# Final phase: first level chunks prepared during the masked maximum search, search scratch moved onto idle output buffers, products split by chunk

A Trainium2 kernel in raw Bass, reviewed for correctness before it was run.

## The reference

~~~python
import numpy as np
import jax
import jax.numpy as jnp
def _softmax(x, axis=-1):
    return jax.nn.softmax(x, axis=axis)
def _gelu(x):
    return jax.nn.gelu(x, approximate=True)
def _silu(x):
    return jax.nn.silu(x)
def _sigmoid(x):
    return jax.nn.sigmoid(x)
def _layernorm(x, axis=-1, eps=1e-05):
    m = jnp.mean(x, axis=axis, keepdims=True)
    v = jnp.var(x, axis=axis, keepdims=True)
    return (x - m) / jnp.sqrt(v + eps)
def _scatter_add(tgt, idx, src, axis=0):
    return tgt.at[idx].add(src)
def _segment_sum(src, seg, n):
    return jax.ops.segment_sum(src, seg, n)
kernel_name = 'mk_xattn_ffn_d1_seqx_r2_b9cb98'
def setup_inputs(seed: int=0):
    np.random.seed(seed)
    _w = jnp.asarray
    def _rec_inputs():
        import jax
        import jax.numpy as jnp
        _rk = jax.random.key(seed)
        x = 7.22e-05 + 1 * jax.random.normal(jax.random.fold_in(_rk, 1), (16, 512, 512), jnp.float32)
        _lenS = 512 - jax.random.randint(jax.random.fold_in(_rk, 7), (16,), 0, max(1, 512 // 4) + 1, jnp.int32)
        _lenS2 = 120 - jax.random.randint(jax.random.fold_in(_rk, 8), (16,), 0, max(1, 120 // 4) + 1, jnp.int32)
        _ctx_1024P = jax.random.normal(jax.random.fold_in(_rk, 11), (16, 16, 512), jnp.float32)
        _ctx_1024c = jax.random.dirichlet(jax.random.fold_in(_rk, 511), 0.3 * jnp.ones((16,), jnp.float32), (16, 120))
        _ctx_1024t = jnp.einsum('bsk,bkd->bsd', _ctx_1024c, _ctx_1024P)
        _ctx_1024t = _ctx_1024t * jax.lax.rsqrt(jnp.mean(jnp.square(_ctx_1024t)) + 1e-12) * 0.953939
        ctx_1024 = 4.13588e-05 + 0.999923 * (_ctx_1024t + 0.3 * jax.random.normal(jax.random.fold_in(_rk, 611), (16, 120, 512), jnp.float32))
        return (x, ctx_1024)
    x, ctx_1024 = _rec_inputs()
    def _L0_xattn_setup():
        import jax, jax.numpy as jnp
        import numpy as np
        import math
        B, S, D_MODEL, N_HEAD = (4, 1024, 512, 16)
        D_K = D_MODEL // N_HEAD
        ROPE_THETA = 10000.0
        def _rope(x):
            b, h, s, d = x.shape
            inv_freq = ROPE_THETA ** (-jnp.arange(0, d, 2, dtype=jnp.float32) / d)
            ang = jnp.arange(s, dtype=jnp.float32)[:, None] * inv_freq[None, :]
            cos, sin = (jnp.cos(ang), jnp.sin(ang))
            x1, x2 = (x[..., 0::2], x[..., 1::2])
            r1 = x1 * cos - x2 * sin
            r2 = x1 * sin + x2 * cos
            return jnp.stack([r1, r2], axis=-1).reshape(b, h, s, d)
        def _split(x):
            b, s, d = x.shape
            return x.reshape(b, s, N_HEAD, d // N_HEAD).transpose(0, 2, 1, 3)
        key = jax.random.key(seed)
        ks = jax.random.split(key, 7)
        sc = 1.0 / math.sqrt(D_MODEL)
        return {'q': jax.random.normal(ks[0], (B, S, D_MODEL), jnp.float32), 'k': jax.random.normal(ks[1], (B, S, D_MODEL), jnp.float32), 'v': jax.random.normal(ks[2], (B, S, D_MODEL), jnp.float32), 'Wq': jax.random.normal(ks[3], (D_MODEL, D_MODEL), jnp.float32) * sc, 'Wk': jax.random.normal(ks[4], (D_MODEL, D_MODEL), jnp.float32) * sc, 'Wv': jax.random.normal(ks[5], (D_MODEL, D_MODEL), jnp.float32) * sc, 'Wo': jax.random.normal(ks[6], (D_MODEL, D_MODEL), jnp.float32) * sc}
    _L0_xattn_all = _L0_xattn_setup()
    _L0_xattn_in = {k: v for k, v in _L0_xattn_all.items() if k in ('Wq', 'Wk', 'Wv', 'Wo')}
    del _L0_xattn_all
    def _L0_ffn_setup():
        import jax, jax.numpy as jnp
        import numpy as np
        BLOCK = 32
        W_BITS = 4
        ACT_BITS = 16
        def act_qdq(x):
            qmax = 2.0 ** (ACT_BITS - 1) - 1.0
            scale = jnp.maximum(jnp.max(jnp.abs(x)) / qmax, 1e-12)
            return jnp.clip(jnp.round(x / scale), -qmax - 1.0, qmax) * scale
        def fixed_qdq_u16(x):
            scale = 1.0 / 65536.0
            return jnp.clip(jnp.round(x / scale), 0.0, 65535.0) * scale
        def lpbq_dequant(w):
            O, I = w.shape
            qmax = 2.0 ** (W_BITS - 1) - 1.0
            wb = w.reshape(O, I // BLOCK, BLOCK)
            s = jnp.maximum(jnp.max(jnp.abs(wb), axis=-1, keepdims=True) / qmax, 1e-12)
            wq = jnp.clip(jnp.round(wb / s), -qmax - 1.0, qmax) * s
            return wq.reshape(O, I)
        key = jax.random.key(seed)
        k1, k2, k3, k4 = jax.random.split(key, 4)
        B, S, H, I = (2, 2048, 512, 1536)
        x = jax.random.normal(k1, (B, S, H), jnp.float32)
        w_gate = jax.random.normal(k2, (I, H), jnp.float32) * 0.02
        w_up = jax.random.normal(k3, (I, H), jnp.float32) * 0.02
        w_down = jax.random.normal(k4, (H, I), jnp.float32) * 0.02
        return {'x': x, 'w_gate': w_gate, 'w_up': w_up, 'w_down': w_down}
    _L0_ffn_all = _L0_ffn_setup()
    _L0_ffn_in = {k: v for k, v in _L0_ffn_all.items() if k in ('w_gate', 'w_up', 'w_down')}
    del _L0_ffn_all
    return {'x': x, 'ctx_1024': ctx_1024, 'L0_xattn_Wq': _L0_xattn_in['Wq'], 'L0_xattn_Wk': _L0_xattn_in['Wk'], 'L0_xattn_Wv': _L0_xattn_in['Wv'], 'L0_xattn_Wo': _L0_xattn_in['Wo'], 'L0_ffn_w_gate': _L0_ffn_in['w_gate'], 'L0_ffn_w_up': _L0_ffn_in['w_up'], 'L0_ffn_w_down': _L0_ffn_in['w_down']}
def reference(x, ctx_1024, L0_xattn_Wq, L0_xattn_Wk, L0_xattn_Wv, L0_xattn_Wo, L0_ffn_w_gate, L0_ffn_w_up, L0_ffn_w_down):
    import jax
    import jax.numpy as jnp
    def _L0_xattn_ref(q, k, v, Wq, Wk, Wv, Wo):
        import jax, jax.numpy as jnp
        import numpy as np
        import math
        B, S, D_MODEL, N_HEAD = (4, 1024, 512, 16)
        D_K = D_MODEL // N_HEAD
        ROPE_THETA = 10000.0
        def _rope(x):
            b, h, s, d = x.shape
            inv_freq = ROPE_THETA ** (-jnp.arange(0, d, 2, dtype=jnp.float32) / d)
            ang = jnp.arange(s, dtype=jnp.float32)[:, None] * inv_freq[None, :]
            cos, sin = (jnp.cos(ang), jnp.sin(ang))
            x1, x2 = (x[..., 0::2], x[..., 1::2])
            r1 = x1 * cos - x2 * sin
            r2 = x1 * sin + x2 * cos
            return jnp.stack([r1, r2], axis=-1).reshape(b, h, s, d)
        def _split(x):
            b, s, d = x.shape
            return x.reshape(b, s, N_HEAD, d // N_HEAD).transpose(0, 2, 1, 3)
        q = jnp.einsum('bsd,de->bse', q, Wq)
        k = jnp.einsum('bsd,de->bse', k, Wk)
        v = jnp.einsum('bsd,de->bse', v, Wv)
        qh, kh, vh = (_split(q), _split(k), _split(v))
        qh, kh = (_rope(qh), _rope(kh))
        scale = 1.0 / math.sqrt(D_K)
        score = jnp.einsum('bhqd,bhkd->bhqk', qh, kh) * scale
        attn = jax.nn.softmax(score, axis=-1)
        out = jnp.einsum('bhqk,bhkd->bhqd', attn, vh)
        out = out.transpose(0, 2, 1, 3).reshape(q.shape[0], q.shape[1], D_MODEL)
        return jnp.einsum('bsd,de->bse', out, Wo)
    def _L0_ffn_ref(x, w_gate, w_up, w_down):
        import jax, jax.numpy as jnp
        import numpy as np
        BLOCK = 32
        W_BITS = 4
        ACT_BITS = 16
        def act_qdq(x):
            qmax = 2.0 ** (ACT_BITS - 1) - 1.0
            scale = jnp.maximum(jnp.max(jnp.abs(x)) / qmax, 1e-12)
            return jnp.clip(jnp.round(x / scale), -qmax - 1.0, qmax) * scale
        def fixed_qdq_u16(x):
            scale = 1.0 / 65536.0
            return jnp.clip(jnp.round(x / scale), 0.0, 65535.0) * scale
        def lpbq_dequant(w):
            O, I = w.shape
            qmax = 2.0 ** (W_BITS - 1) - 1.0
            wb = w.reshape(O, I // BLOCK, BLOCK)
            s = jnp.maximum(jnp.max(jnp.abs(wb), axis=-1, keepdims=True) / qmax, 1e-12)
            wq = jnp.clip(jnp.round(wb / s), -qmax - 1.0, qmax) * s
            return wq.reshape(O, I)
        x = act_qdq(x)
        up = act_qdq(x @ lpbq_dequant(w_up).T)
        gate = act_qdq(x @ lpbq_dequant(w_gate).T)
        sig = fixed_qdq_u16(jax.nn.sigmoid(gate))
        gate = act_qdq(gate * sig)
        o = act_qdq(gate * up)
        return o @ lpbq_dequant(w_down).T
    x = x + _L0_xattn_ref(_layernorm(x, axis=-1), ctx_1024, ctx_1024, L0_xattn_Wq, L0_xattn_Wk, L0_xattn_Wv, L0_xattn_Wo)
    x = x + _L0_ffn_ref(_layernorm(x, axis=-1), L0_ffn_w_gate, L0_ffn_w_up, L0_ffn_w_down)
    return x
_drawn_inputs = setup_inputs
def setup_inputs(seed=0):
    import zlib
    import numpy as np
    out = dict(_drawn_inputs(seed))
    spreads = {}
    factors = {}
    for name, (base, spread) in spreads.items():
        noise = np.random.default_rng([zlib.crc32(name.encode()), seed]).standard_normal(out[name].shape)
        drawn = base * np.exp(spread * noise) if base else spread * noise
        out[name] = jnp.asarray(drawn.astype(out[name].dtype))
    for name, factor in factors.items():
        out[name] = (out[name] * factor).astype(out[name].dtype)
    return out
~~~

## The kernel before

This version passed the check below.

Parts that the change does not touch are left out, as marked.

~~~python
import numpy as np
import concourse.bass as bass
from concourse import mybir
from contextlib import ExitStack
FP32 = mybir.dt.float32
FP16 = mybir.dt.float16
BF16 = mybir.dt.bfloat16
I16 = mybir.dt.int16
I32 = mybir.dt.int32
ALU = mybir.AluOpType
ACT = mybir.ActivationFunctionType
AX = mybir.AxisListType
B, S, D, NH, SK, F = 16, 512, 512, 16, 120, 1536
NO = F // 128
QMAX = 32767.0
QS = 4.0
MS = 64.0
SM_SCALE = 1.0 / (float(np.sqrt(32.0)) * QS * QS)
RS = 1024.0
XS = 1024.0
WTOP = 2340.0
class Queues:
# ... lines 23 to 29 left out
    def wait(self, eng, *tokens):
        for t in tokens:
# ... lines 32 to 34 left out
            if self.seen[eng].get(id(s), 0) < v:
                self.seen[eng][id(s)] = v
                self.q[eng].append(lambda e, s=s, v=v: e.wait_ge(s, v))
    def op(self, eng, fn, *waits, inc=True):
        self.wait(eng, *waits)
        if not inc:
# ... lines 41 to 43 left out
        self.count[eng] += 1
        self.q[eng].append(lambda e: fn(e).then_inc(s, 1))
        return (s, self.count[eng])
    def dma(self, eng, slot, out, in_, *waits):
        self.wait(eng, *waits)
        slot[1] += 16
        s = slot[0]
        self.q[eng].append(lambda e: e.dma_start(out, in_).then_inc(s, 16))
        return (s, slot[1])
class Ring:
    def __init__(self, bufs):
        self.bufs, self.free = list(bufs), [(i, ()) for i in range(len(bufs))]
    def take(self):
# ... lines 57 to 61 left out
def build(nc, x, ctxt, wq, wk, wv, wo, w_gate, w_up, w_down, cosq, sinq, cosk, sink, out, scr):
    x1_d, g_d, gq_d, up_d, xt_d, wt_d, hl_d = scr
    stack = ExitStack()
    with stack:
        def sem(name):
            return stack.enter_context(nc.semaphore(name))
        Q = Queues(nc, sem)
# ... lines 69 to 73 left out
        bank = [stack.enter_context(nc.psum_tensor(f"bank{i}", [128, 512], FP32)) for i in range(8)]
        def sbuf(st, name, shape, dt=FP32):
            return st.enter_context(nc.sbuf_tensor(name, shape, dt))
# ... lines 77 to 101 left out
        all_slots = []
        def mkslots(n):
            r = slots(n)
            all_slots.extend(r)
# ... lines 106 to 111 left out
        def gmax(src, n, col, floor, waits):
            t = op("dve", lambda e: e.tensor_reduce(gm[:, 14:15], src[:, 0:n], AX.X, ALU.max), *waits)
            t = op("pool", lambda e: e.partition_all_reduce(gm[:, 15:16], gm[:, 14:15], 128, bass.bass_isa.ReduceOp.max), t)
            return dve_chain(
                lambda e: e.tensor_scalar(gm[:, col:col + 1], gm[:, 15:16], 1.0 / QMAX, floor, ALU.mult, ALU.max),
                lambda e: e.reciprocal(gm[:, col + 1:col + 2], gm[:, col:col + 1]), first=(t,))
        with ExitStack() as st:
            WQ = sbuf(st, "WQ", [128, 2, 4, 512], FP16)
            WO = sbuf(st, "WO", [128, 2, 4, 512], FP16)
            WKV = sbuf(st, "WKV", [128, 2, 4, 512])
# ... lines 122 to 130 left out
            AH = Ring(AHb)
            AHs = mkslots(2)
            def load_w(src, n):
                i, X, fr = AH.take()
                X = X[:].rearrange("p a k n -> p (a k n)").bitcast(FP32).rearrange("p (k n) -> p k n", k=4)
# ... lines 136 to 171 left out
            XT = Ring([sbuf(st, f"XT{i}", [128, 2, 4, 512], FP16) for i in range(2)])
            QE = Ring([sbuf(st, f"QE{i}", [128, 512]) for i in range(2)])
            QW = Ring([sbuf(st, f"QW{i}", [128, 512]) for i in range(2)])
# ... lines 175 to 177 left out
            HL = Ring([sbuf(st, f"HL{i}", [128, 2, 512], FP16) for i in range(2)])
# ... lines 179 to 183 left out
            V = Ring([sbuf(st, f"V{i}", [128, 512]) for i in range(4)])
            CX = Ring([sbuf(st, f"CX{i}", [128, 512]) for i in range(1)])
            CXs = mkslots(1)
            CT = Ring([sbuf(st, f"CT{i}", [128, 4, SK]) for i in range(1)])
            P = Ring([sbuf(st, f"P{i}", [128, 512]) for i in range(5)])
            A = Ring([sbuf(st, f"A{i}", [128, 512]) for i in range(5)])
            RC = Ring([sbuf(st, f"RC{i}", [128, 512]) for i in range(1)])
            RH = Ring([sbuf(st, f"RH{i}", [128, 2, 512], FP16) for i in range(1)])
            XR = Ring([sbuf(st, f"XR{i}", [128, 512]) for i in range(2)])
# ... lines 193 to 201 left out
            MX = Ring([sbuf(st, f"MX{i}", [128, 4, 16]) for i in range(2)])
            MT = Ring([sbuf(st, f"MT{i}", [16, 512], FP16) for i in range(1)])
            MTs = mkslots(1)
            G = Ring(bank[0:4])
            E = Ring(bank[4:7])
            SB = bank[7]
# ... lines 208 to 323 left out
            def qproj(b, c):
# ... lines 325 to 336 left out
                yield from rope(("q", b, c), qn, qe, te, 512, Q4[b % 2][:], c, 1 + (4 * b + c) % 3, Q4s[b % 2][c], Q4f[b % 2][c], ("q4", b, c))
            def rope(key, qn, qe, te, w, dst, c, di, slot, free, name):
                wn, qw, wf_ = QW.take()
                Q.dma("sp", QWs[wn], qw[0:128:2, 0:w], qe[1:128:2, 0:w], te, *wf_)
# ... lines 341 to 525 left out
            def w_scale(key, u):
# ... lines 527 to 531 left out
                wi_[key] += [sn, s_, t]
            def w_scale2(key, u, step):
                s_, t = wi_[key][4:]
                f = [lambda e: e.tensor_reduce(s_[:, 64:65], s_[:, 16:32], AX.X, ALU.max),
                     lambda e: e.tensor_scalar(u, s_[:, 64:65], 1.0 / WTOP, None, ALU.mult),
                     lambda e: e.reciprocal(s_[:, 65:66], u),
                     lambda e: e.tensor_scalar(s_[:, 48:64], s_[:, 16:32], s_[:, 65:66], None, ALU.mult),
                     lambda e: e.reciprocal(s_[:, 32:48], s_[:, 16:32])][step]
                wi_[key][5] = op("dve", f, t)
            def w_quant(key, s_ap, si_ap, stok, done=None):
                i, wb, wt = wi_[key][:3]
                qn, qb, qf = qi.take()
                t = op("dve", lambda e: e.tensor_tensor(v3(qb[:]), v3(wb[:]), bc(si_ap), ALU.mult), wt, stok, *qf)
                t = op("dve", lambda e: e.tensor_tensor(v3(wb[:]), v3(qb[:]), bc(s_ap), ALU.mult), t)
                qi.give(qn, t)
                if done:
                    done(t)
                yield 0.1
                hn, hb, hf = hl.take()
                th = op("act", lambda e: e.activation(hb[:, 0, :], wb[:], ACT.Copy), t, *hf)
                yield 0.05
                tl = op("pool", lambda e: e.tensor_tensor(hb[:, 1, :], wb[:], hb[:, 0, :], ALU.subtract), th, *hf)
                ldr.give(i, tl)
                wi_[key] = (hn, hb, tl)
            def w_store(key, dst):
                hn, hb, tl = wi_[key]
                pn, pk, pf = G.take()
                pv = pk[:].bitcast(FP16).rearrange("p (a k o) -> p a k o", a=2, k=4)
                for a in range(2):
                    for k in range(4):
                        tp = op("pe", lambda e, a=a, k=k: e.transpose(pv[:, a, k, :], hb[:, a, k * 128:(k + 1) * 128], id16[:]),
                                tl, ids, *pf, inc=(a == 1 and k == 3))
                hl.give(hn, tp)
                yield 0.05
                on, ob, of = so.take()
                te = op("act", lambda e: e.activation(ob[:], pv, ACT.Copy), tp, *of)
                G.give(pn, te)
                so.give(on, Q.dma("sp", sos[on], dst, ob[:], te))
            def d_scale(key, m):
                i, wb, wt = wi_[key]
                d = dsc[:, m, :]
                t = op("dve", lambda e: e.tensor_reduce(d[:, 0:16], v3(wb[:]), AX.X, ALU.max, apply_absolute_value=True), wt)
                ldr.give(i, t)
                t = op("dve", lambda e: e.tensor_scalar(d[:, 16:32], d[:, 0:16], 1.0 / 7.0, 1e-12, ALU.mult, ALU.max), t)
                info["ds", m] = op("dve", lambda e: e.reciprocal(d[:, 0:16], d[:, 16:32]), t)
            def d_all(step):
                if step == 0:
                    t = op("dve", lambda e: e.tensor_reduce(gm[:, 12:13], dsc[:, :, 16:32], AX.XY, ALU.max), info["ds", 11])
                    info["da"] = op("pool", lambda e: e.partition_all_reduce(gm[:, 13:14], gm[:, 12:13], 128, bass.bass_isa.ReduceOp.max), t)
                else:
                    info["da"] = dve_chain(lambda e: e.tensor_scalar(uns[:, 24:25], gm[:, 13:14], 1.0 / WTOP, None, ALU.mult),
                                           lambda e: e.reciprocal(uns[:, 25:26], uns[:, 24:25]), first=(info["da"],))
# ... lines 584 to 587 left out
            def push(n, f):
                seq_[0] += 1
                key = (-n, -seq_[0])
                lo_, hi_ = 0, len(later_)
                while lo_ < hi_:
                    mid = (lo_ + hi_) // 2
                    if later_[mid][0] < key:
                        lo_ = mid + 1
                    else:
                        hi_ = mid
                later_.insert(lo_, (key, f))
            def at(n, f, *args):
                push(n, lambda: f(*args))
            def run(n, g):
                for later in g:
                    push(n + later, lambda: g)
                    return
            at(-1.5, do_split, 0)
            at(0.4, do_split, 1)
# ... lines 607 to 634 left out
            at(34.0, d_all, 1)
            gu = [(w, i) for i in range(NO) for w in (0, 1)]
            seq = [("g", w, i) for w, i in gu] + tiles
            for n_, key in enumerate(seq):
                n = 3 + 1.4 * n_ if n_ < 14 else 32.5 + 1.9 * (n_ - 14)
                if key[0] == "g":
                    _, w, i = key
# ... lines 642 to 646 left out
                    def quant_(key):
                        s_, t = wi_[key][4:]
                        sn = wi_[key][3]
                        yield from w_quant(key, s_[:, 48:64], s_[:, 32:48], t, lambda tt: sc.give(sn, tt))
                    at(n + 1.72, quant_, key)
                    at(n + 2.3, w_store, key, wt_d[w, i])
                else:
                    _, r, c = key
                    m_ = 3 * r + c
# ... lines 656 to 661 left out
            while later_:
                key, f = later_.pop()
                g = f()
                if g is not None:
                    run(-key[0], g)
            tg = gmax(amx, 64, 0, 1e-12, (info["hmax"],))
            barrier()
        tg = op("dve", lambda e: e.tensor_scalar(uns[:, 0:24], uns[:, 0:24], gm[:, 0:1], None, ALU.mult))
        WT0 = sbuf(stack, "WT0", [128, NO, 2, 4, 128], FP16)
        with ExitStack() as st:
            WT = [WT0, sbuf(st, "WT1", [128, NO, 2, 4, 128], FP16)]
            wts = mkslots(2)
            for w in range(2):
                for i in range(NO):
                    tws = Q.dma("sp", wts[w], WT[w][:, i, :, :, :], wt_d[w, i])
            twt = [(wts[w][0], wts[w][1]) for w in range(2)]
            XL = Ring([sbuf(st, f"XL{i}", [128, 4, 512]) for i in range(2)])
            XLs = mkslots(2)
            XI = sbuf(st, "XI", [128, 4, 512], I16)
            XH = Ring([sbuf(st, f"XH{i}", [128, 2, 4, 512], FP16) for i in range(1)])
            xif = [None]
            XB = Ring([sbuf(st, f"XB{i}", [128, 4, 2, 512], FP16) for i in range(2)])
            XBs = mkslots(2)
            XBo = mkslots(2)
            OB = Ring([sbuf(st, f"OB{i}", [128, 4, 512]) for i in range(3)])
            OBs = mkslots(3)
            GL = Ring([sbuf(st, f"GL{i}", [128, 2048]) for i in range(2)])
            GLs = mkslots(2)
            GQ = Ring([sbuf(st, f"GQ{i}", [128, 2048], I16) for i in range(2)])
            SG = Ring([sbuf(st, f"SG{i}", [128, 2048]) for i in range(1)])
            SQ = Ring([sbuf(st, f"SQ{i}", [128, 2048], I32) for i in range(2)])
            GS = Ring([sbuf(st, f"GS{i}", [128, 2048]) for i in range(2)])
            GQs = mkslots(2)
            PR = Ring([sbuf(st, f"PR{i}", [128, 2048]) for i in range(1)])
            PM = Ring(bank[0:5])
            PT = Ring(bank[5:8])
# ... lines 698 to 702 left out
            def quant(i):
                n, xl, tl = blk["l", i]
                for j in range(4):
                    t = op("dve", lambda e, j=j: e.tensor_scalar(xl[:, j, :], xl[:, j, :], mv2[:, 4 * i + j, 0:1], rs2[:, 4 * i + j:4 * i + j + 1],
                                                                 ALU.subtract, ALU.mult), tl, tg)
                t = op("dve", lambda e: e.tensor_scalar(XI[:], xl[:], gm[:, 1:2], None, ALU.mult), t, xif[0])
                XL.give(n, t)
                hn, xh, hf = XH.take()
                th = op("dve", lambda e: e.tensor_copy(xh[:, 0, :, :], XI[:]), t, *hf)
                tl = op("dve", lambda e: e.tensor_tensor(xh[:, 1, :, :], XI[:], xh[:, 0, :, :], ALU.subtract), th, *hf)
                xif[0] = tl
                blk["h", i] = (hn, xh, tl)
            def xtr(i, k):
                hn, xh, th = blk["h", i]
                if k == 0:
                    blk["b", i] = XB.take() + ([],)
                n, xb, fr, done = blk["b", i]
                g, pk, pf = PT.take()
                pv = pk[:].bitcast(FP16).rearrange("p (a j t) -> p a j t", a=2, j=4)
                for a in range(2):
                    for j in range(4):
                        t = op("pe", lambda e, a=a, j=j: e.transpose(pv[:, a, j, :], xh[:, a, j, k * 128:(k + 1) * 128], id16[:]),
                               th, *pf, inc=(a == 1 and j == 3))
                te = op("act", lambda e: e.activation(xb[:, k, :, :].rearrange("p a (j t) -> p a j t", j=4), pv, ACT.Copy), t, *fr)
                PT.give(g, te)
                done.append(te)
                if k == 3:
                    XH.give(hn, t)
                    blk["st", i] = Q.dma("sp", XBo[n], xt_d[i], xb[:], te)
            def mm(w, i, ot):
                n, xb, _, done = blk["b", i]
                g, pk, pf = PM.take()
                Wt = WT[w]
                for k in range(4):
                    for wa, xa in ((0, 0), (0, 1), (1, 0)):
                        last = k == 3 and wa == 1
                        t = op("pe", lambda e, k=k, wa=wa, xa=xa, last=last: e.matmul(
                            pk[:], Wt[:, ot, wa, k, :], xb[:, k, xa, :], start=(k == 0 and wa == 0 and xa == 0), stop=last),
                            *done, twt[w], *pf, inc=last)
                c, r = divmod(ot, 4)
                if r == 0:
                    blk["o", w, i, c] = OB.take()
                on, ob, of = blk["o", w, i, c]
                te = op("act", lambda e: e.activation(ob[:, r, :], pk[:], ACT.Copy, scale=uns[:, 12 * w + ot:12 * w + ot + 1]), t, tg, *of)
                PM.give(g, te)
                if ot == NO - 1:
                    XB.give(n, t, blk.get(("st", i)))
                if r == 3:
                    idx = 3 * i + c
                    tm = op("dve", lambda e: e.tensor_reduce(amx[:, idx:idx + 1], ob[:].rearrange("p a t -> p (a t)"), AX.X, ALU.max,
                                                             apply_absolute_value=True), te)
                    td = Q.dma("sp", OBs[on], (g_d, up_d)[w][i, :, c * 2048:(c + 1) * 2048], ob[:].rearrange("p a t -> p (a t)"), te)
                    blk["am"] = tm
                    if w == 0:
                        OB.give(on, tm, td)
                    else:
                        n_, gs, tgs_ = blk["gs", idx]
                        pn, pr, pf = PR.take()
                        tp = op("pool", lambda e: e.tensor_tensor(pr[:], gs[:], ob[:].rearrange("p a t -> p (a t)"), ALU.mult), te, tgs_, *pf)
                        GS.give(n_, tp, blk["amg"])
                        OB.give(on, tm, td, tp)
                        blk["amp"] = op("dve", lambda e: e.tensor_reduce(amp[:, idx:idx + 1], pr[:], AX.X, ALU.max,
                                                                         apply_absolute_value=True), tp)
                        PR.give(pn, blk["amp"])
            ldx(0)
# ... lines 768 to 771 left out
            for i in range(16):
                for ot in range(NO):
                    if ot == 1 and i + 1 < 16:
                        quant(i + 1)
                        if i + 2 < 16:
                            ldx(i + 2)
                    if ot in (5, 6, 7, 8) and i + 1 < 16:
                        xtr(i + 1, ot - 5)
                    mm(0, i, ot)
            tgate = gmax(amx, 48, 2, 1e-12, (blk["am"],))
            barrier()
            def ldb(i):
# ... lines 784 to 790 left out
            def ga(m):
                n, gl, tl = blk["gl", m]
                a, gq, af = GQ.take()
                t = op("act", lambda e: e.activation(gq[:], gl[:], ACT.Copy, scale=gm[:, 3:4]), tl, tgate, *af)
                GL.give(n, t)
                i, c = divmod(m, 3)
                td = Q.dma("sp", GQs[a], gq_d[i, :, c * 2048:(c + 1) * 2048], gq[:], t)
                s, sg, sf = SG.take()
                ts = op("act", lambda e: e.activation(sg[:], gq[:], ACT.Sigmoid, scale=gm[:, 2:3]), t, *sf)
                n, sq_, qf = SQ.take()
                tq = op("act", lambda e: e.activation(sq_[:], sg[:], ACT.Copy, scale=65536.0), ts, *qf)
                SG.give(s, tq)
                blk["ga", m] = (a, gq, td, n, sq_, tq)
            def gb(m):
                a, gq, td, n, sq_, tq = blk["ga", m]
                g, gs, gf = GS.take()
                t = op("dve", lambda e: e.scalar_tensor_tensor(gs[:], sq_[:], 65535.0, gq[:], ALU.min, ALU.mult), tq, *gf)
                GQ.give(a, t, td)
                SQ.give(n, t)
                blk["gs", m] = (g, gs, t)
                blk["amg"] = op("dve", lambda e: e.tensor_reduce(amg[:, m:m + 1], gs[:], AX.X, ALU.max, apply_absolute_value=True), t)
            wds = mkslots(1)[0]
            for i in range(NO):
                twd = Q.dma("sp", wds, WT0[:, i, :, :, :], wt_d[2, i])
            ldb(0)
            ldg(0)
# ... lines 817 to 820 left out
            for i in range(16):
                for ot in range(NO):
                    if ot == 0 and i + 1 < 16:
                        ldb(i + 1)
                    m = 3 * i + ot // 4
                    if ot % 4 == 0:
                        ga(m)
                        if m + 2 < 48:
                            ldg(m + 2)
                    if ot % 4 == 2:
                        gb(m)
                    mm(1, i, ot)
            tup = gmax(amx, 48, 4, 1e-12, (blk["am"],))
            t = op("dve", lambda e: e.tensor_reduce(gm[:, 14:15], amg[:, 0:48], AX.X, ALU.max), blk["amg"], tup)
            t = op("pool", lambda e: e.partition_all_reduce(gm[:, 15:16], gm[:, 14:15], 128, bass.bass_isa.ReduceOp.max), t)
            tgs = dve_chain(
                lambda e: e.tensor_scalar(gm[:, 6:7], gm[:, 15:16], gm[:, 2:3], 1.0 / QMAX, ALU.mult, ALU.mult),
                lambda e: e.tensor_scalar(gm[:, 6:7], gm[:, 6:7], 1e-12 * 65536.0, None, ALU.max),
                lambda e: e.reciprocal(gm[:, 7:8], gm[:, 6:7]),
                lambda e: e.tensor_scalar(gm[:, 7:8], gm[:, 7:8], gm[:, 2:3], None, ALU.mult), first=(t,))
            tamp = blk["amp"]
            barrier()
        with ExitStack() as st:
            WD = WT0[:].rearrange("p (r c) a k o -> p r c a k o", r=4)
            AL = Ring([sbuf(st, f"AL{i}", [128, 2048], I16) for i in range(3)])
            BL = Ring([sbuf(st, f"BL{i}", [128, 2048]) for i in range(3)])
            ALs, BLs = mkslots(3), mkslots(3)
            AQ = Ring([sbuf(st, f"AQ{i}", [128, 2048], I16) for i in range(2)])
            BQ = Ring([sbuf(st, f"BQ{i}", [128, 2048], I16) for i in range(2)])
            SG = sbuf(st, "SGd", [128, 2048])
            SQ = Ring([sbuf(st, f"SQd{i}", [128, 2048], I32) for i in range(1)])
            GS = Ring([sbuf(st, f"GSd{i}", [128, 2048]) for i in range(1)])
            um, ux = sbuf(st, "um", [128, 48]), sbuf(st, "ux", [128, 50])
            ms, mi = sbuf(st, "ms", [128, 3]), sbuf(st, "mi", [128, 3], I32)
            lo = {}
            def ld(m):
                i, c = divmod(m, 3)
                n, a, fr = AL.take()
                ta = Q.dma("sp", ALs[n], a[:], gq_d[i, :, c * 2048:(c + 1) * 2048], *fr)
                n2, b_, fr = BL.take()
                tb = Q.dma("sp", BLs[n2], b_[:], up_d[i, :, c * 2048:(c + 1) * 2048], *fr)
                lo[m] = (n, a, ta, n2, b_, tb)
            sgf = [None]
            def levels(m):
                n, a, ta, n2, b_, tb = lo[m]
                s_, sq_, sf = SQ.take()
                g_, gs, gf = GS.take()
                an, aq, af = AQ.take()
                bn, bq, bf = BQ.take()
                t = op("act", lambda e: e.activation(SG[:], a[:], ACT.Sigmoid, scale=gm[:, 2:3]), ta, sgf[0])
                t = op("act", lambda e: e.activation(sq_[:], SG[:], ACT.Copy, scale=65536.0), t, *sf)
                sgf[0] = t
                t = op("dve", lambda e: e.scalar_tensor_tensor(gs[:], sq_[:], 65535.0, a[:], ALU.min, ALU.mult), t, *gf)
                AL.give(n, t)
                SQ.give(s_, t)
                t1_ = op("act", lambda e: e.activation(aq[:], gs[:], ACT.Copy, scale=gm[:, 7:8]), t, tgs, *af)
                GS.give(g_, t1_)
                t2_ = op("dve", lambda e: e.tensor_scalar(bq[:], b_[:], gm[:, 5:6], None, ALU.mult), tb, tup, *bf)
                BL.give(n2, t2_)
                lo[m] = (an, aq, t1_, bn, bq, t2_)
            t = op("pool", lambda e: e.partition_all_reduce(um[:], amp[:], 128, bass.bass_isa.ReduceOp.max), tamp)
            t = dve_chain(
                lambda e: e.tensor_scalar(ux[:, 0:48], um[:], gm[:, 7:8], gm[:, 5:6], ALU.mult, ALU.mult),
                lambda e: e.tensor_reduce(ux[:, 48:49], ux[:, 0:48], AX.X, ALU.max),
                lambda e: e.tensor_scalar(ux[:, 49:50], ux[:, 48:49], 1.0 - 2.0 ** -18, 2.0 ** 17, ALU.mult, ALU.subtract),
                lambda e: e.scalar_tensor_tensor(um[:], ux[:, 0:48], ux[:, 49:50], pw[:].rearrange("p a b -> p (a b)"), ALU.is_ge, ALU.mult),
                lambda e: e.tensor_reduce(ms[:], um[:].rearrange("p (a b) -> p a b", a=3), AX.X, ALU.add),
                lambda e: e.tensor_copy(mi[:], ms[:]),
                lambda e: e.memset(amx[:], 0.0), first=(t, tgs, tup, tpw))
            tflag = t
            SGc, SQc, GSc = SG, SQ.bufs[0], GS.bufs[0]
            LA, LB = AL.bufs[2], BL.bufs[2]
            LS = mkslots(1)[0]
            AQc, BQc = AQ.bufs[0], BQ.bufs[0]
            regs = {}
            def load_masks(name):
                def f(e):
                    regs[name] = [e.alloc_register(f"m{name}{k}") for k in range(3)] + [e.alloc_register(f"b{name}")]
                    for k in range(3):
                        e.reg_load(regs[name][k], mi[0:1, k:k + 1])
                return f
            def bit(e, name, m):
                r = regs[name]
                e.reg_alu(r[3], r[m // 16], 1 << (m % 16), ALU.bitwise_and)
                return e.If_ne(r[3], 0)
            for name in ("sp", "act", "dve"):
                op(name, load_masks(name), tflag, inc=False)
            sA, sD = Q.own["act"], Q.own["dve"]
            def look(m):
                i, c = divmod(m, 3)
                LS[1] += 32
                vl, va, vd = LS[1], Q.count["act"], Q.count["dve"]
                Q.count["act"] += 2
                Q.count["dve"] += 5
                def f_sp(e):
                    e.wait_ge(sD, vd)
                    with bit(e, "sp", m):
                        e.dma_start(LA[:], gq_d[i, :, c * 2048:(c + 1) * 2048]).then_inc(LS[0], 16)
                        e.dma_start(LB[:], up_d[i, :, c * 2048:(c + 1) * 2048]).then_inc(LS[0], 16)
                    with e.Else():
                        e.sem_inc(LS[0], 32)
                def f_act(e):
                    with bit(e, "act", m):
                        e.wait_ge(LS[0], vl)
                        e.activation(SGc[:], LA[:], ACT.Sigmoid, scale=gm[:, 2:3]).then_inc(sA, 1)
                        e.wait_ge(sA, va + 1)
                        e.activation(SQc[:], SGc[:], ACT.Copy, scale=65536.0).then_inc(sA, 1)
                        e.wait_ge(sA, va + 2)
                    with e.Else():
                        e.sem_inc(sA, 2)
                def f_dve(e):
                    with bit(e, "dve", m):
                        e.wait_ge(LS[0], vl)
                        e.wait_ge(sA, va + 2)
                        e.scalar_tensor_tensor(GSc[:], SQc[:], 65535.0, LA[:], ALU.min, ALU.mult).then_inc(sD, 1)
                        e.wait_ge(sD, vd + 1)
                        e.tensor_scalar(AQc[:], GSc[:], gm[:, 7:8], None, ALU.mult).then_inc(sD, 1)
                        e.tensor_scalar(BQc[:], LB[:], gm[:, 5:6], None, ALU.mult).then_inc(sD, 1)
                        e.wait_ge(sD, vd + 3)
                        e.tensor_tensor(GSc[:], AQc[:], BQc[:], ALU.mult).then_inc(sD, 1)
                        e.wait_ge(sD, vd + 4)
                        e.tensor_reduce(amx[:, m:m + 1], GSc[:], AX.X, ALU.max, apply_absolute_value=True).then_inc(sD, 1)
                        e.wait_ge(sD, vd + 5)
                    with e.Else():
                        e.sem_inc(sD, 5)
                Q.q["sp"].append(f_sp)
                Q.q["act"].append(f_act)
                Q.q["dve"].append(f_dve)
            for m in range(48):
                look(m)
            t3 = (sD, Q.count["dve"])
            t3a = (sA, Q.count["act"])
            t = op("dve", lambda e: e.tensor_reduce(gm[:, 14:15], amx[:, 0:48], AX.X, ALU.max), t3, t3a)
            t = op("pool", lambda e: e.partition_all_reduce(gm[:, 15:16], gm[:, 14:15], 128, bass.bass_isa.ReduceOp.max), t)
            tk = dve_chain(
                lambda e: e.tensor_scalar(gm[:, 12:13], gm[:, 6:7], gm[:, 4:5], 1.0 / 65536.0, ALU.mult, ALU.mult),
                lambda e: e.tensor_scalar(gm[:, 13:14], gm[:, 15:16], gm[:, 12:13], 1.0 / QMAX, ALU.mult, ALU.mult),
                lambda e: e.tensor_scalar(gm[:, 8:9], gm[:, 13:14], 1e-12, None, ALU.max),
                lambda e: e.reciprocal(gm[:, 9:10], gm[:, 8:9]),
                lambda e: e.tensor_scalar(gm[:, 10:11], gm[:, 12:13], gm[:, 9:10], None, ALU.mult),
                lambda e: e.tensor_scalar(gm[:, 11:12], gm[:, 8:9], uns[:, 24:25], None, ALU.mult), first=(t,))
            OQ = Ring([sbuf(st, f"OQ{i}", [128, 2048], I16) for i in range(2)])
            OH = Ring([sbuf(st, f"OH{i}", [128, 2, NO, 512], FP16) for i in range(2)])
            XR = Ring([sbuf(st, f"XRd{i}", [128, 4, 512]) for i in range(2)])
            XRs = mkslots(2)
            Y = Ring([sbuf(st, f"Y{i}", [128, 4, 512]) for i in range(2)])
            Ys = mkslots(2)
            PM = Ring(bank)
            ob = {}
            def make(m):
                i, c = divmod(m, 3)
                if c == 0:
                    ob[i] = OH.take() + ([],)
                on, oh, of, done = ob[i]
                levels(m)
                an, aq, t1_, bn, bq, t2_ = lo[m]
                qn, oq, qf = OQ.take()
                t = op("dve", lambda e: e.scalar_tensor_tensor(oq[:], aq[:], gm[:, 10:11], bq[:], ALU.mult, ALU.mult), t1_, t2_, tk, *qf)
                AQ.give(an, t)
                BQ.give(bn, t)
                v = lambda a_: oh[:, a_, 4 * c:4 * c + 4, :].rearrange("p a t -> p (a t)")
                th = op("act", lambda e: e.activation(v(0), oq[:], ACT.Copy), t, *of)
                tl = op("dve", lambda e: e.tensor_tensor(v(1), oq[:], v(0), ALU.subtract), th, *of)
                OQ.give(qn, tl)
                done.append(tl)
            sgf[0] = t3
            for r_ in (AL, BL, AQ, BQ, SQ, GS):
                r_.free = [(i, (t3,)) for i in range(len(r_.bufs))]
            for m in range(2):
                ld(m)
            mm_next = [0]
            def step():
                m = mm_next[0]
                mm_next[0] += 1
                if m < 48:
                    if m + 2 < 48:
                        ld(m + 2)
                    make(m)
            for _ in range(3):
                step()
            for i in range(16):
                on, oh, of, done = ob[i]
                xn_, xr, xf = XR.take()
                tx = Q.dma("sp", XRs[xn_], xr[:], x1_d[i], *xf)
                yn, y, yf = Y.take()
                for j in range(4):
                    g, pk, pf = PM.take()
                    for a, wa in ((0, 0), (1, 0), (0, 1)):
                        for ot in range(NO):
                            last = wa == 1 and ot == NO - 1
                            t = op("pe", lambda e, a=a, wa=wa, ot=ot, j=j, pk=pk, oh=oh, last=last: e.matmul(
                                pk[:].rearrange("p (r n) -> p r n", r=4), oh[:, a, ot, j * 128:(j + 1) * 128],
                                WD[:, :, ot // 4, wa, ot % 4, :],
                                start=(a == 0 and wa == 0 and ot == 0), stop=last), *done, twd, *pf, inc=last)
                    ty = op("dve", lambda e, j=j, pk=pk, y=y, xr=xr: e.scalar_tensor_tensor(
                        y[:, j, :], pk[:], gm[:, 11:12], xr[:, j, :], ALU.mult, ALU.add), t, tx, tk, *yf)
                    PM.give(g, ty)
                    if j < 3:
                        step()
                OH.give(on, t)
                XR.give(xn_, ty)
                td = Q.dma("sp", Ys[yn], out[i].rearrange("(p j) d -> p j d", j=4), y[:], ty)
                Y.give(yn, td)
            barrier()
        block = stack.enter_context(nc.Block())
        @block.sync
        def _(e):
            for f in Q.q["sp"]:
                f(e)
        @block.scalar
        def _(e):
            for f in Q.q["act"]:
                f(e)
        @block.vector
        def _(e):
            for f in Q.q["dve"]:
                f(e)
        @block.gpsimd
        def _(e):
            for f in Q.q["pool"]:
                f(e)
        @block.tensor
        def _(e):
            for f in Q.q["pe"]:
                f(e)
_INS = ["x", "ctx_1024", "L0_xattn_Wq", "L0_xattn_Wk", "L0_xattn_Wv", "L0_xattn_Wo",
        "L0_ffn_w_gate", "L0_ffn_w_up", "L0_ffn_w_down"]
def _tables():
    inv = (np.float32(10000.0) ** (-np.arange(0, 32, 2, dtype=np.float32) / np.float32(32))).astype(np.float32)
    pos = np.arange(S, dtype=np.float32)
# ... lines 1051 to 1060 left out
    sk = sin[:SK][:, half].T * sign[:, None] * f
    return [np.ascontiguousarray(a.astype(np.float32)) for a in (cq, sq, ck, sk)]
def kernel(**inputs):
    import concourse.bacc as _bacc
# ... lines 1065 to 1067 left out
    for name in _INS:
        a = np.ascontiguousarray(inputs[name])
        arrays[f"in_{name}"] = a
        args.append(nc.dram_tensor(f"in_{name}", a.shape, mybir.dt.from_np(a.dtype), kind="ExternalInput").ap())
    for n, a in enumerate(_tables()):
        arrays[f"tab_{n}"] = a
        args.append(nc.dram_tensor(f"tab_{n}", a.shape, FP32, kind="ExternalInput").ap())
    args.append(nc.dram_tensor("out_0", (B, S, D), FP32, kind="ExternalOutput").ap())
    scr = [nc.dram_tensor(n, s, d, kind="Internal").ap() for n, s, d in (
        ("x1_s", (B, 128, 4, 512), FP32), ("g_s", (B, 128, NO * 512), FP32), ("gq_s", (B, 128, NO * 512), I16),
        ("up_s", (B, 128, NO * 512), FP32), ("xt_s", (B, 128, 4, 2, 512), FP16), ("wt_s", (3, NO, 128, 2, 4, 128), FP16),
        ("hl_s", (4, 128, 2, 512), FP16))]
    build(nc, *args, scr)
    r = _run(nc, [arrays], core_ids=[0])
    return r.results[0]["out_0"]
~~~

## The change

The last phase used to leave its pipeline idle until the masked search for the global maximum had finished. This version issues the first three loads early and computes the quantised gate and up levels of chunks 0 and 1 before the search. The search scratch moves onto `OH`, `XR` and `Y` buffers that are not yet in use. `levels` is split into `sig`, `gated` and `glev` so that ScalarE and VectorE overlap across chunks. The down-projection waits per chunk (`done[c]`), so the first output block can start before all later chunks are ready.

~~~diff
--- before.py
+++ after.py
@@ -849,36 +849,52 @@
             BQ = Ring([sbuf(st, f"BQ{i}", [128, 2048], I16) for i in range(2)])
             SG = sbuf(st, "SGd", [128, 2048])
             SQ = Ring([sbuf(st, f"SQd{i}", [128, 2048], I32) for i in range(1)])
             GS = Ring([sbuf(st, f"GSd{i}", [128, 2048]) for i in range(1)])
+            OQ = Ring([sbuf(st, f"OQ{i}", [128, 2048], I16) for i in range(2)])
+            OH = Ring([sbuf(st, f"OH{i}", [128, 2, NO, 512], FP16) for i in range(2)])
+            XR = Ring([sbuf(st, f"XRd{i}", [128, 4, 512]) for i in range(2)])
+            XRs = mkslots(2)
+            Y = Ring([sbuf(st, f"Y{i}", [128, 4, 512]) for i in range(2)])
+            Ys = mkslots(2)
             um, ux = sbuf(st, "um", [128, 48]), sbuf(st, "ux", [128, 50])
             ms, mi = sbuf(st, "ms", [128, 3]), sbuf(st, "mi", [128, 3], I32)
-            lo = {}
+            lo, ob = {}, {}
             def ld(m):
                 i, c = divmod(m, 3)
                 n, a, fr = AL.take()
                 ta = Q.dma("sp", ALs[n], a[:], gq_d[i, :, c * 2048:(c + 1) * 2048], *fr)
                 n2, b_, fr = BL.take()
                 tb = Q.dma("sp", BLs[n2], b_[:], up_d[i, :, c * 2048:(c + 1) * 2048], *fr)
                 lo[m] = (n, a, ta, n2, b_, tb)
             sgf = [None]
-            def levels(m):
+            def sig(m):
                 n, a, ta, n2, b_, tb = lo[m]
                 s_, sq_, sf = SQ.take()
-                g_, gs, gf = GS.take()
-                an, aq, af = AQ.take()
-                bn, bq, bf = BQ.take()
                 t = op("act", lambda e: e.activation(SG[:], a[:], ACT.Sigmoid, scale=gm[:, 2:3]), ta, sgf[0])
                 t = op("act", lambda e: e.activation(sq_[:], SG[:], ACT.Copy, scale=65536.0), t, *sf)
                 sgf[0] = t
+                lo["s", m] = (s_, sq_, t)
+            def gated(m):
+                n, a, ta, n2, b_, tb = lo[m]
+                s_, sq_, t = lo["s", m]
+                g_, gs, gf = GS.take()
                 t = op("dve", lambda e: e.scalar_tensor_tensor(gs[:], sq_[:], 65535.0, a[:], ALU.min, ALU.mult), t, *gf)
                 AL.give(n, t)
                 SQ.give(s_, t)
-                t1_ = op("act", lambda e: e.activation(aq[:], gs[:], ACT.Copy, scale=gm[:, 7:8]), t, tgs, *af)
-                GS.give(g_, t1_)
-                t2_ = op("dve", lambda e: e.tensor_scalar(bq[:], b_[:], gm[:, 5:6], None, ALU.mult), tb, tup, *bf)
-                BL.give(n2, t2_)
-                lo[m] = (an, aq, t1_, bn, bq, t2_)
+                lo["g", m] = (g_, gs, t)
+                bn, bq, bf = BQ.take()
+                t = op("dve", lambda e: e.tensor_scalar(bq[:], b_[:], gm[:, 5:6], None, ALU.mult), tb, tup, *bf)
+                BL.give(n2, t)
+                lo["b", m] = (bn, bq, t)
+            def glev(m):
+                g_, gs, t = lo["g", m]
+                an, aq, af = AQ.take()
+                t = op("act", lambda e: e.activation(aq[:], gs[:], ACT.Copy, scale=gm[:, 7:8]), t, tgs, *af)
+                GS.give(g_, t)
+                lo["a", m] = (an, aq, t)
+            for m in range(3):
+                ld(m)
             t = op("pool", lambda e: e.partition_all_reduce(um[:], amp[:], 128, bass.bass_isa.ReduceOp.max), tamp)
             t = dve_chain(
                 lambda e: e.tensor_scalar(ux[:, 0:48], um[:], gm[:, 7:8], gm[:, 5:6], ALU.mult, ALU.mult),
                 lambda e: e.tensor_reduce(ux[:, 48:49], ux[:, 0:48], AX.X, ALU.max),
@@ -887,12 +903,18 @@
                 lambda e: e.tensor_reduce(ms[:], um[:].rearrange("p (a b) -> p a b", a=3), AX.X, ALU.add),
                 lambda e: e.tensor_copy(mi[:], ms[:]),
                 lambda e: e.memset(amx[:], 0.0), first=(t, tgs, tup, tpw))
             tflag = t
-            SGc, SQc, GSc = SG, SQ.bufs[0], GS.bufs[0]
-            LA, LB = AL.bufs[2], BL.bufs[2]
+            for m in range(2):
+                sig(m)
+                gated(m)
+                glev(m)
+            flat = lambda a: a[:].rearrange("p j d -> p (j d)")
+            SGc, SQc, GSc = flat(XR.bufs[1]), flat(Y.bufs[0]).bitcast(I32), flat(Y.bufs[1])
             LS = mkslots(1)[0]
-            AQc, BQc = AQ.bufs[0], BQ.bufs[0]
+            o1 = OH.bufs[1][:].rearrange("p a o t -> p (a o t)")
+            LB = o1[:, 0:4096].bitcast(FP32)
+            LA, AQc, BQc = (o1[:, 4096 + 2048 * i:6144 + 2048 * i].bitcast(I16) for i in range(3))
             regs = {}
             def load_masks(name):
                 def f(e):
                     regs[name] = [e.alloc_register(f"m{name}{k}") for k in range(3)] + [e.alloc_register(f"b{name}")]
@@ -912,35 +934,36 @@
                 vl, va, vd = LS[1], Q.count["act"], Q.count["dve"]
                 Q.count["act"] += 2
                 Q.count["dve"] += 5
                 def f_sp(e):
-                    e.wait_ge(sD, vd)
+                    if m:
+                        e.wait_ge(sD, vd)
                     with bit(e, "sp", m):
-                        e.dma_start(LA[:], gq_d[i, :, c * 2048:(c + 1) * 2048]).then_inc(LS[0], 16)
-                        e.dma_start(LB[:], up_d[i, :, c * 2048:(c + 1) * 2048]).then_inc(LS[0], 16)
+                        e.dma_start(LA, gq_d[i, :, c * 2048:(c + 1) * 2048]).then_inc(LS[0], 16)
+                        e.dma_start(LB, up_d[i, :, c * 2048:(c + 1) * 2048]).then_inc(LS[0], 16)
                     with e.Else():
                         e.sem_inc(LS[0], 32)
                 def f_act(e):
                     with bit(e, "act", m):
                         e.wait_ge(LS[0], vl)
-                        e.activation(SGc[:], LA[:], ACT.Sigmoid, scale=gm[:, 2:3]).then_inc(sA, 1)
+                        e.activation(SGc, LA, ACT.Sigmoid, scale=gm[:, 2:3]).then_inc(sA, 1)
                         e.wait_ge(sA, va + 1)
-                        e.activation(SQc[:], SGc[:], ACT.Copy, scale=65536.0).then_inc(sA, 1)
+                        e.activation(SQc, SGc, ACT.Copy, scale=65536.0).then_inc(sA, 1)
                         e.wait_ge(sA, va + 2)
                     with e.Else():
                         e.sem_inc(sA, 2)
                 def f_dve(e):
                     with bit(e, "dve", m):
                         e.wait_ge(LS[0], vl)
                         e.wait_ge(sA, va + 2)
-                        e.scalar_tensor_tensor(GSc[:], SQc[:], 65535.0, LA[:], ALU.min, ALU.mult).then_inc(sD, 1)
+                        e.scalar_tensor_tensor(GSc, SQc, 65535.0, LA, ALU.min, ALU.mult).then_inc(sD, 1)
                         e.wait_ge(sD, vd + 1)
-                        e.tensor_scalar(AQc[:], GSc[:], gm[:, 7:8], None, ALU.mult).then_inc(sD, 1)
-                        e.tensor_scalar(BQc[:], LB[:], gm[:, 5:6], None, ALU.mult).then_inc(sD, 1)
+                        e.tensor_scalar(AQc, GSc, gm[:, 7:8], None, ALU.mult).then_inc(sD, 1)
+                        e.tensor_scalar(BQc, LB, gm[:, 5:6], None, ALU.mult).then_inc(sD, 1)
                         e.wait_ge(sD, vd + 3)
-                        e.tensor_tensor(GSc[:], AQc[:], BQc[:], ALU.mult).then_inc(sD, 1)
+                        e.tensor_tensor(GSc, AQc, BQc, ALU.mult).then_inc(sD, 1)
                         e.wait_ge(sD, vd + 4)
-                        e.tensor_reduce(amx[:, m:m + 1], GSc[:], AX.X, ALU.max, apply_absolute_value=True).then_inc(sD, 1)
+                        e.tensor_reduce(amx[:, m:m + 1], GSc, AX.X, ALU.max, apply_absolute_value=True).then_inc(sD, 1)
                         e.wait_ge(sD, vd + 5)
                     with e.Else():
                         e.sem_inc(sD, 5)
                 Q.q["sp"].append(f_sp)
@@ -958,66 +981,86 @@
                 lambda e: e.tensor_scalar(gm[:, 8:9], gm[:, 13:14], 1e-12, None, ALU.max),
                 lambda e: e.reciprocal(gm[:, 9:10], gm[:, 8:9]),
                 lambda e: e.tensor_scalar(gm[:, 10:11], gm[:, 12:13], gm[:, 9:10], None, ALU.mult),
                 lambda e: e.tensor_scalar(gm[:, 11:12], gm[:, 8:9], uns[:, 24:25], None, ALU.mult), first=(t,))
-            OQ = Ring([sbuf(st, f"OQ{i}", [128, 2048], I16) for i in range(2)])
-            OH = Ring([sbuf(st, f"OH{i}", [128, 2, NO, 512], FP16) for i in range(2)])
-            XR = Ring([sbuf(st, f"XRd{i}", [128, 4, 512]) for i in range(2)])
-            XRs = mkslots(2)
-            Y = Ring([sbuf(st, f"Y{i}", [128, 4, 512]) for i in range(2)])
-            Ys = mkslots(2)
             PM = Ring(bank)
-            ob = {}
             def make(m):
                 i, c = divmod(m, 3)
-                if c == 0:
-                    ob[i] = OH.take() + ([],)
-                on, oh, of, done = ob[i]
-                levels(m)
-                an, aq, t1_, bn, bq, t2_ = lo[m]
-                qn, oq, qf = OQ.take()
-                t = op("dve", lambda e: e.scalar_tensor_tensor(oq[:], aq[:], gm[:, 10:11], bq[:], ALU.mult, ALU.mult), t1_, t2_, tk, *qf)
-                AQ.give(an, t)
-                BQ.give(bn, t)
-                v = lambda a_: oh[:, a_, 4 * c:4 * c + 4, :].rearrange("p a t -> p (a t)")
-                th = op("act", lambda e: e.activation(v(0), oq[:], ACT.Copy), t, *of)
-                tl = op("dve", lambda e: e.tensor_tensor(v(1), oq[:], v(0), ALU.subtract), th, *of)
-                OQ.give(qn, tl)
-                done.append(tl)
-            sgf[0] = t3
-            for r_ in (AL, BL, AQ, BQ, SQ, GS):
-                r_.free = [(i, (t3,)) for i in range(len(r_.bufs))]
-            for m in range(2):
-                ld(m)
+                if m < 48:
+                    if c == 0:
+                        ob[i] = OH.take() + ([],)
+                    on, oh, of, done = ob[i]
+                    if m > 1:
+                        glev(m)
+                    an, aq, t1_ = lo["a", m]
+                    bn, bq, t2_ = lo["b", m]
+                if 1 < m + 1 < 48:
+                    sig(m + 1)
+                if m < 48:
+                    qn, oq, qf = OQ.take()
+                    t = op("dve", lambda e: e.scalar_tensor_tensor(oq[:], aq[:], gm[:, 10:11], bq[:], ALU.mult, ALU.mult), t1_, t2_, tk, *qf)
+                    AQ.give(an, t)
+                    BQ.give(bn, t)
+                    v = lambda a_: oh[:, a_, 4 * c:4 * c + 4, :].rearrange("p a t -> p (a t)")
+                    th = op("act", lambda e: e.activation(v(0), oq[:], ACT.Copy), t, *of, t3a)
+                if 1 < m + 1 < 48:
+                    gated(m + 1)
+                if m < 48:
+                    tl = op("dve", lambda e: e.tensor_tensor(v(1), oq[:], v(0), ALU.subtract), th, *of)
+                    OQ.give(qn, tl)
+                    done.append(tl)
+                if m + 3 < 48:
+                    ld(m + 3)
+            OH.free = [(i, (t3,)) for i in range(2)]
+            XR.free = [(i, (t3,)) for i in range(2)]
+            Y.free = [(i, (t3,)) for i in range(2)]
             mm_next = [0]
             def step():
                 m = mm_next[0]
                 mm_next[0] += 1
-                if m < 48:
-                    if m + 2 < 48:
-                        ld(m + 2)
-                    make(m)
+                make(m)
             for _ in range(3):
                 step()
             for i in range(16):
                 on, oh, of, done = ob[i]
                 xn_, xr, xf = XR.take()
                 tx = Q.dma("sp", XRs[xn_], xr[:], x1_d[i], *xf)
                 yn, y, yf = Y.take()
-                for j in range(4):
-                    g, pk, pf = PM.take()
+                pks = {}
+                def prods(j, c):
+                    if c == 0:
+                        pks[j] = PM.take()
+                    g, pk, pf = pks[j]
                     for a, wa in ((0, 0), (1, 0), (0, 1)):
-                        for ot in range(NO):
-                            last = wa == 1 and ot == NO - 1
-                            t = op("pe", lambda e, a=a, wa=wa, ot=ot, j=j, pk=pk, oh=oh, last=last: e.matmul(
+                        for o4 in range(4):
+                            ot = 4 * c + o4
+                            last = c == 2 and wa == 1 and o4 == 3
+                            t = op("pe", lambda e, a=a, wa=wa, ot=ot, j=j, pk=pk, oh=oh, c=c, o4=o4, last=last: e.matmul(
                                 pk[:].rearrange("p (r n) -> p r n", r=4), oh[:, a, ot, j * 128:(j + 1) * 128],
-                                WD[:, :, ot // 4, wa, ot % 4, :],
-                                start=(a == 0 and wa == 0 and ot == 0), stop=last), *done, twd, *pf, inc=last)
+                                WD[:, :, c, wa, o4, :],
+                                start=(ot == 0 and a == 0 and wa == 0), stop=last), done[c], twd, *pf, inc=last)
+                    return t
+                def ends(j, t):
+                    g, pk, _ = pks[j]
                     ty = op("dve", lambda e, j=j, pk=pk, y=y, xr=xr: e.scalar_tensor_tensor(
                         y[:, j, :], pk[:], gm[:, 11:12], xr[:, j, :], ALU.mult, ALU.add), t, tx, tk, *yf)
                     PM.give(g, ty)
-                    if j < 3:
+                    return ty
+                if i == 0:
+                    for c in range(3):
+                        tt = [prods(j, c) for j in range(4)]
                         step()
+                    for j in range(4):
+                        ty = ends(j, tt[j])
+                    t = tt[3]
+                else:
+                    for j in range(4):
+                        t = prods(j, 0)
+                        t = prods(j, 1)
+                        t = prods(j, 2)
+                        ty = ends(j, t)
+                        if j < 3 and i < 15:
+                            step()
                 OH.give(on, t)
                 XR.give(xn_, ty)
                 td = Q.dma("sp", Ys[yn], out[i].rearrange("(p j) d -> p j d", j=4), y[:], ty)
                 Y.give(yn, td)
~~~

## The check

The check is the build for the chip, then a run in the instruction-level simulator with its race detector on. The run must end, and the outputs must be finite and agree with the reference within bounds. The ways it can end:

A. it passes
B. a data race: two accesses to the same memory (SBUF, PSUM or DRAM) that nothing orders, a PSUM bank conflict among them
C. a semaphore race: a wait that different increments can meet, or an increment or clear that is not ordered with a wait and can change what the wait sees
D. deadlock or hang: instructions wait on each other for ever, whether the build finds the cycle, the simulator stops, or the run times out
E. NaN or inf turns up in an output or on the way
F. wrong values: finite, but they differ from the reference by more than the check allows
G. a read of memory that was never written or still holds another tile's data, or an access out of bounds
H. the build refuses the kernel: no space, an operand or instruction that the hardware rules do not allow, or a check of the builder such as low-precision accumulation
I. the chip stops the program with an error

## The review, before the run

**Space and views.** The same tiles are allocated, only earlier, so the total is unchanged. `o1` has 12288 fp16 elements. `LB` takes 0–4095 and `LA`, `AQc`, `BQc` end at 10240. The bitcasts keep element alignment. Safe.

**Scratch aliasing.** The search writes `OH[1]`, `XR[1]`, `Y[0]` and `Y[1]`. The early work touches only `AL`, `BL`, `SG`, `SQ`, `GS`, `AQ` and `BQ`, so the two do not overlap. Later users wait through `OH.free = [(i, (t3,)) ...]` and its `XR` and `Y` counterparts, and `th` also takes `t3a`. A taken VectorE branch waits for `va + 2`, so `t3` covers ScalarE's reads of `LA` and `SGc`. Safe.

**Rings.** Three loads fill `AL` and `BL`, and `gated(0)` and `gated(1)` return two of each. In `make(m)`, `gated(m+1)` returns a slot before `ld(m+3)` takes one. `AQ` and `BQ` are both full after the early work, and `make(0)` returns one of each before the next take. `SQ` and `GS` alternate with one slot. Steps are 3 + 3 + 14·3 = 48, so every chunk is made once.

**PSUM and PE.** For `i == 0`, four groups are open in four different banks. `start` is set only at `ot == 0, a == 0, wa == 0`. The last product of `c == 2` increments. `done[c]` is exactly the writer of `ot = 4c..4c+3`. Safe.

**Queue cycles.** ScalarE runs `glev(m)`, `sig(m+1)`, `th(m)`. VectorE runs `oq(m)`, `gated(m+1)`, `tl(m)`. Each wait points to earlier work. No deadlock found.

**Numerics.** Only the accumulation order changes.

**Semaphores around the search: the least trusted place.** A skipped chunk advances the counts by bare sequencer operations, `e.sem_inc(sD, 5)` and `e.sem_inc(sA, 2)`. These share the semaphore that engine instructions raise on completion. The Trainium skill's PSUM page says a sequencer-only operation waits for earlier instructions to be dispatched, not completed. Such an increment is sound when nothing on that engine is still in flight.

The old code kept that rule. A barrier had drained ScalarE, VectorE waited for `tflag` (its last instruction), and each taken branch ends with `e.wait_ge(sD, vd + 5)` or `e.wait_ge(sA, va + 2)`.

The new code issues `gated(0)` and `gated(1)` after `tflag`, but `op(name, load_masks(name), tflag, inc=False)` still waits only for `tflag`. Let C be VectorE's count at `look(0)`:
- `tflag` = C−4
- `gs(0)` = C−3, `bq(0)` = C−2
- `gs(1)` = C−1, `bq(1)` = C

`gs(1)` is a 2048-element instruction. After dispatching it and `bq(1)`, the sequencer waits for C−4, loads three mask words and branches.

The masks mark only chunks near the global maximum, typically one of 48, so chunk 0 most likely takes `Else`. With `gs(1)` unfinished, `sD` can jump from C−2 to C+3. ScalarE's `glev(1)` waits for C−1 before reading `GS`. Both the completion of `gs(1)` and the bare increment can satisfy that wait. In the second case it reads the single `GS` buffer while it is being written.

SP's `wait_ge(sD, C+5)` for chunk 1 is ambiguous too. Two skipped chunks give +10, which passes it without `bq(1)`.

ScalarE has the same shape with `glev(1)` in flight before `sem_inc(sA, 2)`. It is benign there, since VectorE's later use follows `t3a`.

No line drains VectorE or ScalarE before `look(0)`. A wait on the last `bq` and `glev` tokens would close the gap. The forecast fails if the checker treats a same-engine `sem_inc` as ordered behind earlier completions.

Chances: A 33%, B 11%, C 45%, D 2%, E 1%, F 4%, G 1%, H 3%, I 0%.

Forecast: C.

## The result

The version failed with a semaphore race.

~~~text
SemaphoreRace: Activation (I-6077) waits for semaphore $101 s_dve >= 1769, which can be met by DVE (I-10552) (incremented it to 1768), DVE (I-10554) (incremented it to 1769) and also by DVE (I-10576) (incremented it to 1775): on hardware the wait may pass after either.
~~~

## The repair

A later version passed the same check. Against the failing version:

~~~diff
--- before.py
+++ after.py
@@ -963,18 +963,20 @@
                         e.tensor_tensor(GSc, AQc, BQc, ALU.mult).then_inc(sD, 1)
                         e.wait_ge(sD, vd + 4)
                         e.tensor_reduce(amx[:, m:m + 1], GSc, AX.X, ALU.max, apply_absolute_value=True).then_inc(sD, 1)
                         e.wait_ge(sD, vd + 5)
                     with e.Else():
                         e.sem_inc(sD, 5)
                 Q.q["sp"].append(f_sp)
                 Q.q["act"].append(f_act)
                 Q.q["dve"].append(f_dve)
+            Q.wait("act", (sA, Q.count["act"]))
+            Q.wait("dve", (sD, Q.count["dve"]))
             for m in range(48):
                 look(m)
             t3 = (sD, Q.count["dve"])
             t3a = (sA, Q.count["act"])
             t = op("dve", lambda e: e.tensor_reduce(gm[:, 14:15], amx[:, 0:48], AX.X, ALU.max), t3, t3a)
             t = op("pool", lambda e: e.partition_all_reduce(gm[:, 15:16], gm[:, 14:15], 128, bass.bass_isa.ReduceOp.max), t)
             tk = dve_chain(
                 lambda e: e.tensor_scalar(gm[:, 12:13], gm[:, 6:7], gm[:, 4:5], 1.0 / 65536.0, ALU.mult, ALU.mult),
                 lambda e: e.tensor_scalar(gm[:, 13:14], gm[:, 15:16], gm[:, 12:13], 1.0 / QMAX, ALU.mult, ALU.mult),
~~~

## Why

**Which instructions the message names.** Let C be VectorE's count when `look(0)` is built. Four VectorE instructions follow `tflag` in `gated(0)` and `gated(1)`, so `tflag` is C−4, `gs(0)` is C−3, `bq(0)` is C−2, `gs(1)` is C−1 and `bq(1)` is C. If chunk 0 is skipped, `e.sem_inc(sD, 5)` takes the semaphore to C+5.

The tool's 1775 fits C+5, so C is 1770. Then 1768 is `bq(0)`, 1769 is `gs(1)`, and 1775 is the bare increment in the `Else` of chunk 0. Of ScalarE's waits on `s_dve` around here, only one has the value 1769. It is in `glev(1)`, which reads `gs` and so waits for the token of `gs(1)`. `glev(0)` waits for `gs(0)`, at 1767; `sig(1)` needs the same token, which `Q.wait` has then already seen.

The other way to reach 1775 in chunk 0 would be the fifth instruction of a taken branch. That instruction sits behind `e.wait_ge(sD, vd + 4)`, which is 1774 and needs both named instructions complete, so it would be ordered behind them. The values therefore point to the skipped branch.

**Order of events.** VectorE's queue holds `tflag`, `gs(0)`, `bq(0)`, `gs(1)`, `bq(1)`, the mask loads, and then `look(0)`. The mask loads wait only for `tflag`: `op(name, load_masks(name), tflag, inc=False)`. Nothing between `gs(1)` and the branch waits for `gs(1)`. The bare increment can therefore arrive while `gs(1)` is unfinished and lift the count past 1769. `glev(1)` could then read the single `GS` buffer too early.

The version before the change had no VectorE instruction between `tflag` and the search, so waiting for `tflag` left VectorE empty. Moving the level work in between broke that rule while the `look` code kept relying on it.

**The repair.** `Q.wait("dve", (sD, Q.count["dve"]))` puts a wait for 1770 into VectorE's own queue before `look(0)`. Only the engine's instructions can reach 1770 there, because the first bare increment comes later in the same queue. When it fires, `gs(1)` and `bq(1)` are complete. `glev(1)` can still find 1775 in the semaphore, but by then its data is there. The repair cures the fault and does not merely silence the check. It also settles SP's wait for chunk 1, which is C+5.

`Q.wait("act", (sA, Q.count["act"]))` does the same for ScalarE, where only `glev(1)` can be in flight at the first `e.sem_inc(sA, 2)`. The message does not concern `sA`. Call ScalarE's count A, which is `glev(1)`'s token. The waits for smaller counts have passed before `glev(1)` can start, since it needs `gs(1)`, which needs A−1. The later reader of its result comes after `t3a`. That line looks like a precaution from the shown code.

**What the evidence does not settle.** No run has one of the two lines alone, so whether the checker would have reported `sA` as well is not run. The message says the wait "may pass after either". It does not show that wrong data was read. The printed diff contains no other change.

## On a chip

It could do harm on a chip: the Trainium skill's PSUM page says a sequencer operation waits only for earlier instructions to be dispatched, so the bare increment can fire while `gs(1)` is still writing. `glev(1)` could then quantise part of an old or half-written `GS` tile and give wrong values for chunk 1, with no error. That the window is hit in practice, given the mask loads and the branch in between, is shown by nothing here.

## The review in hindsight

The review was right on the letter and on the place. The deciding step was asking what is in flight when a sequencer increment shares a semaphore with engine completions, and then counting `tflag` as C−4 against `bq(1)` as C. With C = 1770, its wait for C−1 is the tool's 1769, and its skipped branch reaches C+5, the tool's 1775. The repair it proposed, a wait on the last `bq` and `glev` tokens, is what the later version does.

One detail was narrower than the message. The step "`sD` can jump from C−2 to C+3" takes `bq(0)` as complete, whereas the tool lists the increment to 1768 as well. Nothing on VectorE waits for `bq(0)` before the branch, so it too can be counted as unfinished. The conclusion is the same.

## What to carry to other kernels

When a bare semaphore increment stands in for skipped engine work, list every engine instruction before it in the same queue whose completion raises the same semaphore, and find the wait that drains them. A change that moves new work in front of such a block can break the drain even if the block itself is untouched. Check the token the block waits for against the engine's count at that point: if the two differ, instructions may be in flight. A wait on the full count in the engine's own queue closed the gap here.
